# A change to a kernel

A Trainium2 kernel in raw Bass. Each change is traced through the code before it is run; then its result is given, and at the end why.

## The inputs

From the reference program:

~~~python
kernel_name = 'mk_conv_preact_d4_conv_nhwc128_r4_9e9ab4'
~~~

The reference program's inputs, by name, type and shape:

~~~text
x: float32 [4, 32, 32, 32]
L0_conv_w_off: float32 [72, 32]
L0_conv_b_off: float32 [72]
L0_conv_w_def: float32 [32, 32, 3, 3]
L1_conv_w_qkv: float32 [32, 96]
L1_conv_b_qkv: float32 [96]
L1_conv_rpb: float32 [4, 13, 13]
L1_conv_w_proj: float32 [32, 32]
L1_conv_b_proj: float32 [32]
L2_conv_in_proj_w: float32 [128, 32]
L2_conv_conv_w: float32 [64, 4]
L2_conv_conv_b: float32 [64]
L2_conv_x_proj_w: float32 [34, 64]
L2_conv_dt_proj_w: float32 [64, 2]
L2_conv_dt_proj_b: float32 [64]
L2_conv_A_log: float32 [64, 16]
L2_conv_D: float32 [64]
L2_conv_conv_w_b: float32 [64, 4]
L2_conv_conv_b_b: float32 [64]
L2_conv_x_proj_w_b: float32 [34, 64]
L2_conv_dt_proj_w_b: float32 [64, 2]
L2_conv_dt_proj_b_b: float32 [64]
L2_conv_A_log_b: float32 [64, 16]
L2_conv_D_b: float32 [64]
L2_conv_conv_w_s: float32 [64, 4]
L2_conv_conv_b_s: float32 [64]
L2_conv_x_proj_w_s: float32 [34, 64]
L2_conv_dt_proj_w_s: float32 [64, 2]
L2_conv_dt_proj_b_s: float32 [64]
L2_conv_A_log_s: float32 [64, 16]
L2_conv_D_s: float32 [64]
L2_conv_out_proj_w: float32 [32, 64]
L3_conv_W: float32 [3, 3, 32, 64]
L3_conv_b: float32 [64]
~~~

## The kernel

This version passes the check below. Parts that the changes do not touch are left out, as marked.

~~~python
from contextlib import ExitStack
import concourse.bass as bass
from concourse import mybir
from concourse.alu_op_type import AluOpType as ALU
ACT = mybir.ActivationFunctionType
F32 = mybir.dt.float32
BF16 = mybir.dt.bfloat16
I32 = mybir.dt.int32
AX = mybir.AxisListType
P = 128
B = 4
C = 32
T = C * C
HALF = 512
BIG = 1e30
G, CG, TAPS = 4, 8, 9
PAD = 2
W1 = C + 2 * PAD
NCHK = 3
KQ = 2 * TAPS // NCHK
CHK = KQ * B * G
NH, HD, WIN = 4, 8, 7
QROWS = 4
NBLK = C // QROWS
EDGE, INNER = 2 * P, 3 * P
NSB = 4
BIASW = EDGE + INNER + EDGE
DI, NS, KC, RANK = 64, 16, 4, 2
DIRS, PAIRS = 3, 2
DP = DIRS * PAIRS
NPAR = KC + 3 + NS
SLICES = 16
CGRP, CPER = 4, 8
def key_tiles(i):
    lo, hi = max(i - 1, 0), min(i + 1, NBLK - 1)
    off = 0 if i == 0 else (EDGE if i < NBLK - 1 else EDGE + INNER)
    near = (0, EDGE) if hi - lo == 1 else (P - C * (WIN // 2), 2 * P + C * (WIN // 2))
    return list(range(lo, hi + 1)), off, near
LEAD = 4
LOOPED = {
# ... lines 41 to 45 left out
def above(n):
    return n + LEAD
class Tally:
    def __init__(self, eng, sem):
        self.eng, self.sem, self.n = eng, sem, 0
    def __call__(self, ins):
        self.n += 1
        ins.then_inc(self.sem, 1)
        return self.n
    def sync(self, n=None):
        self.eng.wait_ge(self.sem, self.n if n is None else n)
def build(nc, d, out):
    with ExitStack() as ctx:
        def sb(name, shape, dt=F32):
            return ctx.enter_context(nc.sbuf_tensor(name, shape, dt))
        def sem(name):
            return ctx.enter_context(nc.semaphore(name))
        ps = ctx.enter_context(nc.psum_tensor("ps", [P, 8, HALF], F32))
        def bank2(i):
            return ps[:, i:i + 2, :].rearrange("p a n -> p (a n)")
        x0 = sb("x0", [P, T])
        x1 = sb("x1", [P, T])
        x1t = sb("x1t", [P, T])
        x2t = sb("x2t", [P, T])
        x3t = sb("x3t", [P, T])
# ... lines 71 to 77 left out
        w_attn = sb("w_attn", [P, 4, P])
        b_attn = sb("b_attn", [P, 4])
        w_in = sb("w_in", [P, 4, P])
        w_xp = sb("w_xp", [P, DIRS, 2, 3, 2, NS])
        w_xd = sb("w_xd", [P, DIRS, 2, RANK])
        xp_raw = sb("xp_raw", [P, DIRS, RANK + 2 * NS])
        w_dt = sb("w_dt", [2 * RANK, DIRS, P])
        w_out = sb("w_out", [P, PAIRS, P])
        par = sb("par", [P, DIRS, NPAR])
        a_col = sb("a_col", [P, DIRS, PAIRS, NS])
        d_col = sb("d_col", [P, DIRS, PAIRS])
# ... lines 89 to 93 left out
        ARENA = 40300
        arena = sb("arena", [P, ARENA])
        class Carve:
            def __init__(self):
                self.at = 0
# ... lines 99 to 113 left out
        cv = Carve()
        w_off = cv(TAPS, 2, B, G, CG)
        w_off_raw = cv(TAPS * 2, G)
        w_def = cv(TAPS, P)
# ... lines 118 to 129 left out
        cv = Carve()
        cv.at = TAPS * 2 * P + TAPS * 2 * G + TAPS * P + 2 * TAPS * 2 + 3 * C + 9 * W1 * W1
# ... lines 132 to 143 left out
        cv = Carve()
# ... lines 145 to 157 left out
        cv.at = absd_at
        bias_late = cv(2, BIASW)
        bias = [x2t[:, 0:BIASW], x3t[:, 0:BIASW], bias_late[:, 0], bias_late[:, 1]]
        cv = Carve()
        zs = cv(PAIRS, T)
        u = cv(DIRS, PAIRS, T)
        delta = cv(DP, T)
        du = cv(DP, T)
        split_b = cv(DP, T, dt=BF16, rows=96)
        split_c = cv(DP, T, dt=BF16, rows=96)
        sel = cv(NS, P, dt=BF16, rows=96)
        da = cv(2, T)
        dbu = cv(2, T)
        hs = cv(2, T)
        c_sb = cv(2, T)
        hc = cv(2, T)
        xs = cv(2, T + KC - 1)
        dt_raw = x0[0:2 * RANK, :]
        acc_c = da
        res96 = dbu
        mid96 = hs
        sp = [c_sb, hc]
        RING = 4
        hs_ring = [hs[:, 0], hs[:, 1], xs[:, 0, 0:T], xs[:, 1, 0:T]]
        c_ring = [c_sb[:, 0], c_sb[:, 1], x1[:], x1t[:]]
        hc_ring = [hc[:, 0], hc[:, 1], x3t[:], xn[:]]
        cv = Carve()
        WP = C + 2
# ... lines 186 to 198 left out
        NU = 2
# ... lines 200 to 205 left out
        xn_rows = nc.dram_tensor("xn_rows", (P, C, C), F32, kind="Internal").ap()
        rpb_pad = nc.dram_tensor("rpb_pad", (NH, 13, C, C), F32, kind="Internal").ap()
        s_ld = {k: sem("ld_" + k) for k in
                ("x", "off", "def", "attn", "mamba", "conv", "pad", "rpb", "fill", "bias", "sel", "b4",
                 "ot", "rows")}
        s_zero = sem("weights_zeroed")
        v_own, a_own, g_own = sem("vector_own"), sem("scalar_own"), sem("gpsimd_own")
        s = {}
        def S(name):
            if name not in s:
                s[name] = sem(name)
            return s[name]
        OFF_LOADS = 16 * (B * (1 + G) + 3)
        FAR_LOADS = 16 * (G + G + 2 + 1 + B * G)
        ATTN_LOADS = 16 * (B * 8 + 1)
        MAMBA_LOADS = 16 * (4 * 3 + 6 + B + 1)
        NT = 2 * CGRP
        units = [(n, i) for n in range(NH) for i in range(NBLK)]
        NUNIT = len(units)
        LAG_TURN, LAG_COPY, LAG_PV = 2, 3, 4
        def pexp_buffer(t):
            i = units[t][1]
            return NSB if i == 0 else (NSB + 1 if i == NBLK - 1 else t % NSB)
        block = ctx.enter_context(nc.Block())
        @block.sync
        def _(eng):
            eng.dma_start(x0[:], d["x"]).then_inc(s_ld["x"], 16)
            eng.dma_start(ones_b[:], d["c_ones"]).then_inc(s_ld["x"], 16)
            eng.dma_start(ident[:], d["c_ident"]).then_inc(s_ld["x"], 16)
# ... lines 235 to 268 left out
            for p in range(PAIRS):
                for j in range(2):
# ... lines 271 to 273 left out
                    for part in range(2):
                        eng.dma_start(w_in[q, 2 * part + p, r], d["win"][:, DI * part:DI * part + DI]).then_inc(s_ld["mamba"], 16)
                    eng.dma_start(w_out[r, p, q], d["wout"]).then_inc(s_ld["mamba"], 16)
            for j in range(2):
                r = slice(DI * j, DI * j + DI)
                eng.dma_start(xp_raw[r], d["xproj"]).then_inc(s_ld["mamba"], 16)
                eng.dma_start(par[r], d["par"]).then_inc(s_ld["mamba"], 16)
                eng.dma_start(w_dt[RANK * j:RANK * j + RANK, :, r], d["dtw"]).then_inc(s_ld["mamba"], 16)
            for b in range(B):
                q = slice(C * b, C * b + C)
                eng.dma_start(b_conv[q], d["bconv"]).then_inc(s_ld["mamba"], 16)
            eng.dma_start(ycol[:], d["c_ycol"]).then_inc(s_ld["mamba"], 16)
            eng.wait_ge(s_ld["rpb"], 16 * NH * (2 * lo + 1))
            eng.wait_ge(S("far"), 1)
            for n in range(NH):
                eng.dma_start(bias[n], d["c_far"][0:1, 0:BIASW].to_broadcast([P, BIASW])).then_inc(s_ld["fill"], 16)
            eng.wait_ge(s_ld["fill"], 16 * NH)
            for r in range(QROWS):
                q = slice(C * r, C * r + C)
# ... lines 293 to 316 left out
            for b in range(B):
                eng.wait_ge(S("ot_b"), above(b + 1))
                eng.dma_start(ot[C * b:C * b + C, :], ot_b[0:C, b, :]).then_inc(s_ld["ot"], 16)
                eng.dma_start(os[C * b:C * b + C, :], ot_b[C:2 * C, b, :]).then_inc(s_ld["ot"], 16)
            eng.wait_ge(S("x2t"), 1)
            eng.dma_start(sel, d["c_sel"].rearrange("p (n m) -> p n m", m=P)).then_inc(s_ld["sel"], 16)
            eng.wait_ge(S("x3t"), 1)
            eng.wait_ge(S("conv_cleared"), 1)
            for b in range(B):
                q = slice(C * b, C * b + C)
                eng.dma_start(w_conv[q, :, :, q].rearrange("p t a n -> p (t a) n"),
                              d["wconv"].rearrange("c t a n -> c (t a) n")).then_inc(s_ld["conv"], 16)
            for q in range(2):
                eng.dma_start(grid[:, q, :], d["c_grid"][q:q + 1, :].to_broadcast([P, T])).then_inc(s_ld["conv"], 16)
            eng.dma_start(selc, d["c_selc"].rearrange("p (g q m) -> p g q m", g=CGRP, q=2)).then_inc(s_ld["b4"], 16)
            eng.dma_start(chsel, d["c_chsel"].rearrange("p (b n) -> p b n", b=B)).then_inc(s_ld["b4"], 16)
            for q in range(2):
                for k, part in enumerate((chi, cmid, clo)):
# ... lines 335 to 344 left out
        def _(pe):
            for name in LOOPED["tensor"].split():
                pe.sem_inc(S(name), LEAD)
            def mm(o, l, r, start=True, stop=True, **k):
                return pe.matmul(o, l, r, start=start, stop=stop, **k)
            def halves(dst, lhs, rhs, start=True, stop=True):
                for h in range(2):
                    last = mm(dst[:, HALF * h:HALF * h + HALF], lhs, rhs(h), start, stop)
                return last
# ... lines 354 to 358 left out
            def rows(kind, ky, kx, h):
                r0 = ky + 1 + 16 * h
                return img[:, kind, r0:r0 + 16, kx + 1:kx + 1 + C]
            pe.wait_ge(S("w_off"), B)
            pe.wait_ge(S("img"), 1)
            def offsets(k):
                if k:
                    pe.wait_ge(S("hats"), 4 * k)
                for q in range(2):
                    last = halves(bank2(2 * q), w_off[:, k, q].rearrange("p b g c -> p (b g c)"),
                                  lambda h: img[:, IMG_0, PAD + 16 * h:PAD + 16 * h + 16, PAD:PAD + C])
                last.then_inc(S("off"), 1)
# ... lines 371 to 430 left out
            def scores(b, t):
                n, i = units[t]
                if i == 0:
                    pe.wait_ge(S("qz"), above(b * NH + (n + 1)))
                pe.wait_ge(S("neg"), above(b * NUNIT + (t - 2 if t >= 3 else t - 1)))
                tiles, _, (lo, hi) = key_tiles(i)
                mm(ps[:, (0, 1, 6)[t % 3], lo:hi], qz[:, n % 2, P * i:P * i + P],
                   kt[:, P * tiles[0] + lo:P * tiles[0] + hi]).then_inc(S("sc"), 1)
            def pt_done(b, t):
                pe.wait_ge(S("pt_a" if t % 2 else "pt_v"), above(b * (NUNIT // 2) + (t // 2 + 1)))
            def turn(b, t):
                tiles, _, _ = key_tiles(units[t % NUNIT][1])
                pe.wait_ge(S("pexp"), above(b * NUNIT + (t + 1)))
                pt_done(b, t - 3 if t % NUNIT >= 3 else t - 2)
                for c in range(len(tiles)):
                    last = pe.transpose(ps[:, (2, 3, 7)[t % NUNIT % 3], P * c:P * c + P],
                                        pexp[:, pexp_buffer(t % NUNIT), P * c:P * c + P], ident[:])
                last.then_inc(S("turned"), 1)
            def values(b, t):
                n, i = units[t % NUNIT]
                tiles, _, _ = key_tiles(i)
                if t == 0:
                    pe.wait_ge(S("vz"), above(b + 1))
                    pe.wait_ge(S("ot_b"), above(b))
                pt_done(b, t)
                for c, tile in enumerate(tiles):
                    last = mm(ps[0:2 * C, 4 + i // 4, P * (i % 4):P * (i % 4) + P], vz[:, tile, n].rearrange("p a c -> p (a c)"),
                              pt[:, t % NSB, P * c:P * c + P], start=(n == 0 and i % 4 == 0 and c == 0),
                              stop=(n == NH - 1 and c == len(tiles) - 1), skip_group_check=True)
                last.then_inc(S("pv"), 1)
            def attend(b, first):
                for t in range(NUNIT):
                    scores(b, t)
                    if t >= LAG_TURN or not first:
                        turn(b, t - LAG_TURN)
                    if t >= LAG_PV or not first:
                        values(b, t - LAG_PV)
# ... lines 468 to 471 left out
                if t < LAG_TURN:
                    turn(B, t - LAG_TURN)
                values(B, t - LAG_PV)
            pe.wait_ge(S("attended"), 1)
            halves(bank2(0), w_attn[:, 3], lambda h: ot[:, HALF * h:HALF * h + HALF]).then_inc(S("proj"), 1)
            pe.wait_ge(s_ld["mamba"], MAMBA_LOADS)
            pe.wait_ge(S("xn3"), 1)
            for m in range(4):
                halves(bank2(2 * m), w_in[:, m], lambda h: xn[:, HALF * h:HALF * h + HALF]).then_inc(S("xz"), 1)
            pe.wait_ge(S("w_xp"), 14)
            pe.wait_ge(S("xs"), DP)
            for t in range(DP):
                dr, p = divmod(t, PAIRS)
                pe.wait_ge(S("u"), t + 1)
                if t:
                    pe.wait_ge(S("bc_read"), 2 * t)
                for w in range(2):
                    halves(bank2(2 * w)[0:96], w_xp[:, dr, w].rearrange("p s j n -> p (s j n)"),
                           lambda h: u[:, dr, p, HALF * h:HALF * h + HALF]).then_inc(S("bc"), 1)
                halves(bank2(4)[0:2 * RANK], w_xd[:, dr].rearrange("p j r -> p (j r)"),
                       lambda h: u[:, dr, p, HALF * h:HALF * h + HALF]).then_inc(S("dtr"), 1)
                pe.wait_ge(S("dtr_copied"), t + 1)
                if t:
                    pe.wait_ge(S("relu_dt"), t)
                    pe.wait_ge(S("e_dt"), t)
                halves(bank2(6), w_dt[:, dr], lambda h: dt_raw[:, HALF * h:HALF * h + HALF]).then_inc(S("dtf"), 1)
            pe.wait_ge(s_ld["sel"], 16)
            pe.wait_ge(S("du"), DP)
            def spread(t, n):
                pe.wait_ge(S("dbu"), above(t * NS + (n - 1)))
                for h in range(2):
                    last = mm(ps[:, 2 * (n % 2) + h, :], sel[:, n], split_b[:, t, HALF * h:HALF * h + HALF])
                last.then_inc(S("b_rep"), 1)
                pe.wait_ge(S("c_copied"), above(t * NS + n))
                for h in range(2):
                    last = mm(ps[:, 4 + h, :], sel[:, n], split_c[:, t, HALF * h:HALF * h + HALF])
                last.then_inc(S("c_rep"), 1)
            def collect(t, n):
                pe.wait_ge(S("hc"), above(t * NS + (n + 1)))
                if n == 0:
                    pe.wait_ge(S("y_read"), above(t))
                for h in range(2):
                    last = mm(ps[:, 6 + h, :], ident[:], hc_ring[n % RING][:, HALF * h:HALF * h + HALF],
                              start=(n == 0), stop=(n == NS - 1))
                last.then_inc(S("y_acc"), 1)
            def states(t, more):
                for n in range(NS):
                    if n + AHEAD < NS:
                        spread(t, n + AHEAD)
                    elif more:
                        spread(t + 1, n + AHEAD - NS)
                    collect(t, n)
            AHEAD = 3
# ... lines 525 to 552 left out
                def spread4(t):
                    g, h = divmod(t, 2)
                    pe.wait_ge(S("abs"), above(j * NT + t - 1))
                    for q in range(2):
                        last = mm(ps[:, 2 * (t % 2) + q, :], selc[:, g, q], crow[:, j, HALF * h:HALF * h + HALF])
                    last.then_inc(S("crep"), 1)
                def sample(t):
                    g, h = divmod(t, 2)
                    if h == 0:
                        pe.wait_ge(S("stat"), above(j * (2 * CGRP) + (2 * g + 2)))
                    pe.wait_ge(S("nhat"), above(j * NT + (t + 1)))
                    pe.wait_ge(S("prod"), above(j * NT + t - 1))
                    mm(ps[:, 4 + t % 2, :], xstat[:, g % 2].rearrange("p b x -> p (b x)"),
                       nhat[:, t % 2, 0, :]).then_inc(S("rowmix"), 1)
                def gather(t):
                    g, h = divmod(t, 2)
                    pe.wait_ge(S("prod"), above(j * NT + (t + 1)))
                    mm(ps[:, 6 + h, :], ostat[:, g % 2].rearrange("p b c -> p (b c)"),
                       prod[:, t % 2, :], start=False, stop=False, skip_group_check=True).then_inc(S("gath"), 1)
# ... lines 572 to 583 left out
        def _(ve):
            for name in LOOPED["vector"].split():
                ve.sem_inc(S(name), LEAD)
            own = Tally(ve, v_own)
            def tt(o, a, b, op):
                return ve.tensor_tensor(o, a, b, op)
            for w in (w_def, w_attn[:], w_in[:], w_out[:], w_dt[:]):
                last = ve.memset(w, 0.0)
            last.then_inc(s_zero, 1)
            own(ve.memset(img[:, IMG_0], 0.0))
            x3 = x0[:].rearrange("p (h w) -> p h w", w=C)
            xc3 = xc.rearrange("p (h w) -> p h w", w=C)
            ve.wait_ge(s_ld["x"], 48)
            ve.tensor_reduce(small[:, 0:C], x3.rearrange("p h w -> p w h"), AX.X, ALU.add).then_inc(S("sum1"), 1)
            ve.wait_ge(S("mean1"), 1)
            own(tt(xc3, x3, ps[:, 6, 0:C].unsqueeze(1).to_broadcast([P, C, C]), ALU.subtract))
            own.sync()
            own(tt(sq, xc, xc, ALU.mult))
            own.sync()
            ve.tensor_reduce(small[:, C:2 * C], sq.rearrange("p (h w) -> p w h", w=C), AX.X, ALU.add).then_inc(S("sum2"), 1)
            ve.wait_ge(S("var1"), 1)
            ve.tensor_scalar(stat1[:, 0], ps[:, 7, 0:C], 1e-5, None, ALU.add).then_inc(S("var1e"), 1)
# ... lines 606 to 611 left out
            def shifted(kind, dy, dx, r0=1, r1=W1 - 1):
                return img[:, kind, r0 + dy:r1 + dy, 1 + dx:W1 - 1 + dx]
# ... lines 614 to 624 left out
                def im(kind):
                    return img[:, kind, ky + 1:ky + 1 + C, kx + 1:kx + 1 + C]
                def square(a):
                    return a.rearrange("p (h w) -> p h w", w=C)
# ... lines 629 to 693 left out
            def normalize(x, name):
                for h in range(2):
                    own(ve.bn_stats(small[:, 8 + 6 * h:14 + 6 * h], x[:, HALF * h:HALF * h + HALF]))
                own.sync()
                own(ve.bn_aggr(small[:, 20:22], small[:, 8:20]))
                own.sync()
                ve.tensor_scalar(small[:, 22:23], small[:, 21:22], 1e-5, None, ALU.add).then_inc(S(name + "_var"), 1)
                ve.wait_ge(S(name + "_std"), 1)
                own(ve.reciprocal(small[:, 24:25], small[:, 23:24]))
                own.sync()
                ve.tensor_scalar(xn[:], x[:], small[:, 20:21], small[:, 24:25], ALU.subtract, ALU.mult).then_inc(S(name), 1)
# ... lines 705 to 710 left out
            def place_values(b):
                ve.wait_ge(S("pv"), above(b * NUNIT))
                ve.wait_ge(s_zero, 1)
                for n in range(NH):
                    last = ve.tensor_copy(vz[:, :, n, 0, HD * n:HD * n + HD], vt[:, :, bass.ds(b * C + HD * n, HD)])
                last.then_inc(S("vz"), 1)
            def mask_q(b, n):
                ve.wait_ge(S("sc"), above(b * NUNIT + NBLK * (n - 1) if n else 0))
                ve.tensor_scalar(qz[:, n % 2], qt, qmask[:, bass.ds(b * NH + n, 1)], None, ALU.mult).then_inc(S("qz"), 1)
            def copy_turned(b, t):
                w = P * len(key_tiles(units[t % NUNIT][1])[0])
                ve.wait_ge(S("turned"), above(b * NUNIT + (t + 1)))
                ve.wait_ge(S("pv"), above(b * NUNIT + (t - NSB + 1)))
                ve.tensor_copy(pt[:, t % NSB, 0:w], ps[:, (2, 3, 7)[t % NUNIT % 3], 0:w]).then_inc(S("pt_v"), 1)
# ... lines 725 to 753 left out
            own.sync()
            ve.tensor_scalar(ot, ot, b_attn[:, 2:3], None, ALU.add).then_inc(S("attended"), 1)
            ve.wait_ge(S("proj"), 1)
            ve.scalar_tensor_tensor(out=x2t[:], in0=bank2(0), scalar=b_attn[:, 3:4], in1=x1t[:], op0=ALU.add, op1=ALU.add).then_inc(S("x2t"), 1)
            ve.wait_ge(S("x2t"), 1)
            normalize(x2t, "xn3")
            ve.wait_ge(s_ld["mamba"], MAMBA_LOADS)
            own(ve.memset(xs[:, :, 0:KC - 1], 0.0))
            ve.wait_ge(S("xz"), 2)
            own.sync()
            for t in range(DP):
                dr, p = divmod(t, PAIRS)
                src = bank2(2 * p)
                dst = xs[:, t % 2, KC - 1:KC - 1 + T]
                if dr == 1:
                    src = src[:, ::-1]
                elif dr == 2:
                    dst = dst.rearrange("p (m s) -> p m s", s=SLICES)
                    src = src.rearrange("p (s m) -> p m s", s=SLICES)
                ve.tensor_copy(dst, src).then_inc(S("xs"), 1)
                ve.wait_ge(S("xs"), t + 1)
                a = acc_c[:, t % 2]
                if t >= 2:
                    ve.wait_ge(S("u"), t - 1)
                own(ve.tensor_scalar(a, xs[:, t % 2, 0:T], par[:, dr, 0:1], par[:, dr, KC:KC + 1], ALU.mult, ALU.add))
                for k in range(1, KC):
                    own.sync()
                    last = ve.scalar_tensor_tensor(out=a, in0=xs[:, t % 2, k:k + T], scalar=par[:, dr, k:k + 1], in1=a,
                                                   op0=ALU.mult, op1=ALU.add)
                    if k < KC - 1:
                        own(last)
                last.then_inc(S("conv1d"), 1)
                ve.wait_ge(S("conv1d"), t + 1)
            for t in range(DP):
                dr, p = divmod(t, PAIRS)
                for w, dst in enumerate((split_b, split_c)):
                    ve.wait_ge(S("hi"), 2 * t + w + 1)
                    if t:
                        own.sync()
                    r96 = res96[0:96, w]
                    tt(r96, bank2(2 * w)[0:96], dst[:, t], ALU.subtract).then_inc(S("bc_read"), 1)
                    ve.wait_ge(S("bc_read"), 2 * t + w + 1)
                    own(ve.tensor_copy(dst[32:64, t], r96[32:64]))
                    mid = mid96[64:96, w, 0:T // 2].bitcast(BF16)
                    own(ve.tensor_copy(mid, r96[64:96]))
                    own.sync()
                    own(tt(dst[64:96, t], r96[64:96], mid, ALU.subtract))
                ve.wait_ge(S("dtf"), t + 1)
                ve.wait_ge(S("e_dt"), t + 1)
                ve.tensor_scalar(delta[:, t], bank2(6), par[:, dr, KC + 1:KC + 2], 0.0, ALU.add, ALU.max).then_inc(S("relu_dt"), 1)
                ve.wait_ge(S("one_e"), t + 1)
                e, l = sp[0][:, t % 2], sp[1][:, t % 2]
                ve.scalar_tensor_tensor(out=e, in0=l, scalar=-1.0, in1=e, op0=ALU.add, op1=ALU.subtract).then_inc(S("round_e"), 1)
                ve.wait_ge(S("ln"), t + 1)
                ve.wait_ge(S("relu_dt"), t + 1)
                own(tt(delta[:, t], delta[:, t], sp[1][:, t % 2], ALU.add))
                own.sync()
                own(tt(delta[:, t], delta[:, t], sp[0][:, t % 2], ALU.subtract))
                own.sync()
                tt(du[:, t], delta[:, t], u[:, dr, p], ALU.mult).then_inc(S("du"), 1)
            ve.wait_ge(S("du"), DP)
            def inject(t, n):
                ve.wait_ge(S("b_rep"), above(t * NS + (n + 1)))
                ve.wait_ge(S("scan"), above(t * NS + (n - 1)))
                ve.wait_ge(s_zero, 1)
                tt(dbu[:, n % 2], du[:, t], bank2(2 * (n % 2)), ALU.mult).then_inc(S("dbu"), 1)
            def scan(t, n):
                ve.wait_ge(S("da"), above(t * NS + (n + 1)))
                ve.wait_ge(S("dbu"), above(t * NS + (n + 1)))
                ve.wait_ge(S("hc"), above(t * NS + (n - RING + 1)))
                ve.tensor_tensor_scan(hs_ring[n % RING], da[:, n % 2], dbu[:, n % 2], 0.0, ALU.mult, ALU.add).then_inc(S("scan"), 1)
            def read_y(t):
                ve.wait_ge(S("y_acc"), above((t + 1) * NS))
                ud = u.rearrange("p d q t -> p (d q) t")[:, t]
                ve.wait_ge(s_zero, 1)
                ve.scalar_tensor_tensor(out=ud, in0=ud, scalar=d_col[:].rearrange("p d q -> p (d q)")[:, bass.ds(t, 1)],
                                        in1=bank2(6), op0=ALU.mult, op1=ALU.add).then_inc(S("y_read"), 1)
            def states(t, first):
                inject(t, 0)
                for n in range(NS):
                    if n + 1 < NS:
                        inject(t, n + 1)
                    scan(t, n)
                    if n == 1 and not first:
                        read_y(t - 1)
# ... lines 839 to 880 left out
                def hat4(t):
                    ve.wait_ge(S("abs"), above(j * NT + (t + 1)))
                    ve.wait_ge(S("rowmix"), above(j * NT + t - 1))
                    ve.wait_ge(S("prod"), above(j * NT + t - 1))
                    ve.tensor_scalar(nhat[:, t % 2], ahat[:, t % 2], 1.0, 1.0, ALU.min, ALU.subtract).then_inc(S("nhat"), 1)
                def product(t):
                    ve.wait_ge(S("rowmix"), above(j * NT + (t + 1)))
                    ve.wait_ge(S("nhat"), above(j * NT + (t + 1)))
                    ve.wait_ge(S("gath"), above(j * NT + t - 1))
                    tt(prod[:, t % 2], ps[:, 4 + t % 2, :], nhat[:, t % 2, 1], ALU.mult).then_inc(S("prod"), 1)
# ... lines 891 to 902 left out
        def _(ac):
# ... lines 904 to 936 left out
            def root(name):
                ac.wait_ge(S(name + "_var"), 1)
                ac.activation(small[:, 23:24], small[:, 22:23], ACT.Sqrt).then_inc(S(name + "_std"), 1)
# ... lines 940 to 944 left out
            def copy_turned(b, t):
                w = P * len(key_tiles(units[t % NUNIT][1])[0])
                ac.wait_ge(S("turned"), above(b * NUNIT + (t + 1)))
                ac.wait_ge(S("pv"), above(b * NUNIT + (t - NSB + 1)))
                ac.activation(pt[:, t % NSB, 0:w], ps[:, (2, 3, 7)[t % NUNIT % 3], 0:w], ACT.Copy).then_inc(S("pt_a"), 1)
            def copy_sums(b):
                ac.wait_ge(S("pv"), above(b * NUNIT + NUNIT))
                ac.wait_ge(s_ld["attn"], ATTN_LOADS)
                ac.activation(ot_b[:, b, :], bank2(4)[0:2 * C], ACT.Copy).then_inc(S("ot_b"), 1)
            def attend(b, first):
                for t in range(NUNIT):
                    lo, hi = key_tiles(units[t][1])[2]
                    if t == LAG_PV and not first:
                        copy_sums(b - 1)
                    ac.wait_ge(S("neg"), above(b * NUNIT + (t + 1)))
                    ac.wait_ge(S("turned"), above(b * NUNIT + (t - NSB + 1)))
                    ac.activation(pexp[:, pexp_buffer(t), lo:hi], sc[:, t % NSB, lo:hi], ACT.Exp, bias=nmax[:, t % NSB:t % NSB + 1],
                                  scale=-1.0).then_inc(S("pexp"), 1)
                    if (t - LAG_COPY) % 2 and (t >= LAG_COPY or not first):
                        copy_turned(b, t - LAG_COPY)
# ... lines 965 to 969 left out
                if (t - LAG_COPY) % 2:
                    copy_turned(B, t - LAG_COPY)
            copy_sums(B - 1)
            root("xn3")
            for p in range(PAIRS):
                ac.wait_ge(S("xz"), 3 + p)
                ac.activation(zs[:, p], bank2(4 + 2 * p), ACT.Silu).then_inc(S("zs"), 1)
            for t in range(DP):
                dr, p = divmod(t, PAIRS)
                ac.wait_ge(S("conv1d"), t + 1)
                ac.activation(u[:, dr, p], acc_c[:, t % 2], ACT.Silu).then_inc(S("u"), 1)
            a_all = a_col[:].rearrange("p d q n -> p (d q n)")
            ac.wait_ge(S("a_log"), PAIRS)
            own(ac.activation(a_all, a_all, ACT.Exp))
            own.sync()
            ac.mul(a_all, a_all, -1.0).then_inc(S("a_neg"), 1)
            for t in range(DP):
                dr, p = divmod(t, PAIRS)
                for w, dst in enumerate((split_b, split_c)):
                    ac.wait_ge(S("bc"), 2 * t + w + 1)
                    ac.activation(dst[:, t], bank2(2 * w)[0:96], ACT.Copy).then_inc(S("hi"), 1)
                ac.wait_ge(S("dtr"), t + 1)
                ac.activation(dt_raw, bank2(4)[0:2 * RANK], ACT.Copy).then_inc(S("dtr_copied"), 1)
                ac.wait_ge(S("dtf"), t + 1)
                if t >= 2:
                    ac.wait_ge(S("du"), t - 1)
                e, l = sp[0][:, t % 2], sp[1][:, t % 2]
                own(ac.activation(l, bank2(6), ACT.Abs, bias=par[:, dr, KC + 1:KC + 2]))
                own.sync()
                ac.activation(e, l, ACT.Exp, scale=-1.0).then_inc(S("e_dt"), 1)
                ac.wait_ge(S("round_e"), t + 1)
                ac.activation(l, l, ACT.Ln).then_inc(S("ln"), 1)
            ac.wait_ge(S("du"), DP)
            ac.wait_ge(S("a_neg"), 1)
            with ac.Fori(0, DP) as t:
                for n in range(NS):
                    ac.wait_ge(S("scan"), above(t * NS + (n - 1)))
                    ac.wait_ge(S("a_neg"), 1)
                    ac.activation(da[:, n % 2], delta[:, t], ACT.Exp, scale=a_all[:, bass.ds(t * NS + n, 1)]).then_inc(S("da"), 1)
                    ac.wait_ge(S("c_rep"), above(t * NS + (n + 1)))
                    ac.wait_ge(S("hc"), above(t * NS + (n - RING + 1)))
                    ac.activation(c_ring[n % RING], bank2(4), ACT.Copy).then_inc(S("c_copied"), 1)
            root("xn4")
            ac.wait_ge(S("nycol"), 1)
# ... lines 1014 to 1020 left out
        def _(gp):
# ... lines 1022 to 1024 left out
            def mul(o, a, b):
                return gp.tensor_tensor(o, a, b, ALU.mult)
            def add(o, a, b):
                return gp.tensor_tensor(o, a, b, ALU.add)
            gp.wait_ge(s_ld["off"], OFF_LOADS)
            own(gp.tensor_scalar(b_off_neg, b_off, -1.0, None, ALU.mult))
            own.sync()
# ... lines 1032 to 1036 left out
                gp.tensor_copy(wo[q, :, b], w_off_raw[q].unsqueeze(3).to_broadcast([C, 2 * TAPS, G, CG])).then_inc(S("w_off"), 1)
                gp.wait_ge(S("w_off"), b + 1)
            own(gp.memset(w_xp[:], 0.0))
            own(gp.memset(w_xd[:], 0.0))
            gp.wait_ge(S("diffs"), 1)
            for k in range(TAPS):
                ky, kx = divmod(k, 3)
                def im(kind):
                    return img[:, kind, ky + 1:ky + 1 + C, kx + 1:kx + 1 + C]
                def square(a):
                    return a.rearrange("p (h w) -> p h w", w=C)
# ... lines 1048 to 1059 left out
                mul(term[:, k % 2, 1], hats[:, k % 2, 2], tmp_p[:, 1]).then_inc(S("term_m"), 1)
            gp.wait_ge(S("x1t"), 1)
            gp.memset(pexp, 0.0).then_inc(S("pexp_cleared"), 1)
            own(gp.memset(vz, 0.0))
# ... lines 1064 to 1066 left out
            last.then_inc(S("vz_cleared"), 1)
            gp.wait_ge(s_ld["mamba"], MAMBA_LOADS)
            own.sync()
            for j in range(2):
                r = slice(DI * j, DI * j + DI)
                for w in range(2):
                    raw = xp_raw[r, :, RANK + NS * w:RANK + NS * w + NS]
                    for k in range(3):
                        gp.tensor_copy(w_xp[r, :, w, k, j, :], raw).then_inc(S("w_xp"), 1)
                gp.tensor_copy(w_xd[r, :, j, :], xp_raw[r, :, 0:RANK]).then_inc(S("w_xp"), 1)
                gp.wait_ge(S("w_xp"), 7 * (j + 1))
            for p in range(PAIRS):
                own(gp.tensor_copy(d_col[:, :, p:p + 1], par[:, :, KC + 2:KC + 3]))
                gp.tensor_copy(a_col[:, :, p, :], par[:, :, KC + 3:]).then_inc(S("a_log"), 1)
            gp.tensor_scalar(nycol[:], ycol[:], -1.0, None, ALU.mult).then_inc(S("nycol"), 1)
            for t in range(DP):
                e, l = sp[0][:, t % 2], sp[1][:, t % 2]
                gp.wait_ge(S("e_dt"), t + 1)
                gp.tensor_scalar(l, e, 1.0, None, ALU.add).then_inc(S("one_e"), 1)
            gp.wait_ge(S("du"), DP)
            with gp.Fori(0, DP) as t:
                for n in range(NS):
                    gp.wait_ge(S("scan"), above(t * NS + (n + 1)))
                    gp.wait_ge(S("c_copied"), above(t * NS + (n + 1)))
                    gp.wait_ge(S("y_acc"), above(t * NS + (n - RING + 1)))
                    gp.wait_ge(S("du"), DP)
                    mul(hc_ring[n % RING], hs_ring[n % RING], c_ring[n % RING]).then_inc(S("hc"), 1)
            gp.wait_ge(S("xrow"), 1)
            gp.wait_ge(s_ld["b4"], 32)
            with gp.Fori(0, CPER) as j:
                for g in range(CGRP):
# ... lines 1098 to 1127 left out
    sel = (state[:, None, None] == np.arange(NS)[None, :, None]) & (batch[:, None, None] == (p // DI)[None, None, :])
# ... lines 1129 to 1138 left out
def laid_out(i):
    import numpy as np
    a = {k: np.asarray(v) for k, v in i.items()}
    sfx = ("", "_b", "_s")
# ... lines 1143 to 1146 left out
    m = {
# ... lines 1148 to 1154 left out
        "win": a["L2_conv_in_proj_w"].T,
        "par": np.concatenate(cols, 2),
        "xproj": np.stack([a["L2_conv_x_proj_w" + x].T for x in sfx], 1),
        "dtw": np.stack([a["L2_conv_dt_proj_w" + x].T for x in sfx], 1),
        "wout": a["L2_conv_out_proj_w"].T,
        "wconv": a["L3_conv_W"].reshape(9, C, C, 2).transpose(1, 0, 3, 2),
        "bconv": a["L3_conv_b"].reshape(C, 2),
# ... lines 1162 to 1164 left out
def kernel(**inputs):
# ... lines 1166 to 1171 left out
    for name, a in laid_out(inputs).items():
        arrays[f"in_{name}"] = a
        d[name] = nc.dram_tensor(f"in_{name}", a.shape, _mybir.dt.from_np(a.dtype), kind="ExternalInput").ap()
    out = nc.dram_tensor("out_0", (B, C, C, C), _mybir.dt.float32, kind="ExternalOutput").ap()
# ... lines 1176 to 1178 left out
~~~

## The check

Each version is built for the chip and then run in the instruction-level simulator with its race detector on. The run must end, and the outputs must be finite and agree with the reference within bounds. A version can fail by a data race, a semaphore race, a deadlock, NaN or inf, wrong values, a read of memory that it has not written, or a refusal by the build. The simulator fills memory that was never written with NaN and refuses most reads of bytes that still belong to an earlier tile.

## Change 1, to the kernel above

~~~diff
--- before.py
+++ after.py
@@ -78,10 +78,11 @@
         w_attn = sb("w_attn", [P, 4, P])
         b_attn = sb("b_attn", [P, 4])
         w_in = sb("w_in", [P, 4, P])
-        w_xp = sb("w_xp", [P, DIRS, 2, 3, 2, NS])
-        w_xd = sb("w_xd", [P, DIRS, 2, RANK])
+        w_xp = sb("w_xp", [P, DIRS, 2, 2, NS])
         xp_raw = sb("xp_raw", [P, DIRS, RANK + 2 * NS])
+        w_low = sb("w_low", [2 * RANK, DIRS, P])
         w_dt = sb("w_dt", [2 * RANK, DIRS, P])
+        w_step = sb("w_step", [P, DIRS, P])
         w_out = sb("w_out", [P, PAIRS, P])
         par = sb("par", [P, DIRS, NPAR])
         a_col = sb("a_col", [P, DIRS, PAIRS, NS])
@@ -171,12 +172,12 @@
         hs = cv(2, T)
         c_sb = cv(2, T)
         hc = cv(2, T)
-        xs = cv(2, T + KC - 1)
-        dt_raw = x0[0:2 * RANK, :]
+        xs = cv(2, T + 2 * (KC - 1))
+        xs_sliced = [v[:, 4:6].rearrange("p t n -> p (t n)")[:, 0:T + KC - 1] for v in (du, delta)]
         acc_c = da
-        res96 = dbu
-        mid96 = hs
-        sp = [c_sb, hc]
+        one_e = [c_sb[:, 0], c_sb[:, 1], hc[:, 0], hc[:, 1], hs[:, 0], hs[:, 1]]
+        rest = dbu
+        parts = [[v[:, HALF * k:HALF * k + HALF].bitcast(BF16) for k in range(2)] for v in (x1, x1t, x3t)]
         RING = 4
         hs_ring = [hs[:, 0], hs[:, 1], xs[:, 0, 0:T], xs[:, 1, 0:T]]
         c_ring = [c_sb[:, 0], c_sb[:, 1], x1[:], x1t[:]]
@@ -206,7 +207,7 @@
         xn_rows = nc.dram_tensor("xn_rows", (P, C, C), F32, kind="Internal").ap()
         rpb_pad = nc.dram_tensor("rpb_pad", (NH, 13, C, C), F32, kind="Internal").ap()
         s_ld = {k: sem("ld_" + k) for k in
-                ("x", "off", "def", "attn", "mamba", "conv", "pad", "rpb", "fill", "bias", "sel", "b4",
+                ("x", "off", "def", "attn", "mamba", "conv", "pad", "rpb", "fill", "bias", "sel", "parts", "b4",
                  "ot", "rows")}
         s_zero = sem("weights_zeroed")
         v_own, a_own, g_own = sem("vector_own"), sem("scalar_own"), sem("gpsimd_own")
@@ -218,7 +219,7 @@
         OFF_LOADS = 16 * (B * (1 + G) + 3)
         FAR_LOADS = 16 * (G + G + 2 + 1 + B * G)
         ATTN_LOADS = 16 * (B * 8 + 1)
-        MAMBA_LOADS = 16 * (4 * 3 + 6 + B + 1)
+        MAMBA_LOADS = 16 * (4 * 3 + 8 + B + 1)
         NT = 2 * CGRP
         units = [(n, i) for n in range(NH) for i in range(NBLK)]
         NUNIT = len(units)
@@ -279,6 +280,7 @@
                 eng.dma_start(xp_raw[r], d["xproj"]).then_inc(s_ld["mamba"], 16)
                 eng.dma_start(par[r], d["par"]).then_inc(s_ld["mamba"], 16)
                 eng.dma_start(w_dt[RANK * j:RANK * j + RANK, :, r], d["dtw"]).then_inc(s_ld["mamba"], 16)
+                eng.dma_start(w_low[RANK * j:RANK * j + RANK, :, r], d["xlow"]).then_inc(s_ld["mamba"], 16)
             for b in range(B):
                 q = slice(C * b, C * b + C)
                 eng.dma_start(b_conv[q], d["bconv"]).then_inc(s_ld["mamba"], 16)
@@ -320,6 +322,13 @@
                 eng.dma_start(os[C * b:C * b + C, :], ot_b[C:2 * C, b, :]).then_inc(s_ld["ot"], 16)
             eng.wait_ge(S("x2t"), 1)
             eng.dma_start(sel, d["c_sel"].rearrange("p (n m) -> p n m", m=P)).then_inc(s_ld["sel"], 16)
+            for dr in range(DIRS):
+                for k in range(3):
+                    eng.wait_ge(S(("part_hi", "part_mid", "part_lo")[k]), dr + 1)
+                    for p in range(PAIRS):
+                        for w, dst in enumerate((split_b, split_c)):
+                            r = C * (2 * p + w)
+                            eng.dma_start(dst[C * k:C * k + C, PAIRS * dr + p], parts[k][dr % 2][r:r + C]).then_inc(s_ld["parts"], 16)
             eng.wait_ge(S("x3t"), 1)
             eng.wait_ge(S("conv_cleared"), 1)
             for b in range(B):
@@ -472,29 +481,34 @@
                 if t < LAG_TURN:
                     turn(B, t - LAG_TURN)
                 values(B, t - LAG_PV)
+            pe.wait_ge(s_ld["mamba"], MAMBA_LOADS)
+            for dr in range(DIRS):
+                last = mm(ps[:, 7, P * dr:P * dr + P], w_low[:, dr], w_dt[:, dr])
+            last.then_inc(S("w_step"), 1)
             pe.wait_ge(S("attended"), 1)
             halves(bank2(0), w_attn[:, 3], lambda h: ot[:, HALF * h:HALF * h + HALF]).then_inc(S("proj"), 1)
-            pe.wait_ge(s_ld["mamba"], MAMBA_LOADS)
+            pe.wait_ge(S("w_step_copied"), 1)
             pe.wait_ge(S("xn3"), 1)
             for m in range(4):
                 halves(bank2(2 * m), w_in[:, m], lambda h: xn[:, HALF * h:HALF * h + HALF]).then_inc(S("xz"), 1)
-            pe.wait_ge(S("w_xp"), 14)
-            pe.wait_ge(S("xs"), DP)
-            for t in range(DP):
-                dr, p = divmod(t, PAIRS)
-                pe.wait_ge(S("u"), t + 1)
-                if t:
-                    pe.wait_ge(S("bc_read"), 2 * t)
-                for w in range(2):
-                    halves(bank2(2 * w)[0:96], w_xp[:, dr, w].rearrange("p s j n -> p (s j n)"),
+            pe.wait_ge(S("w_xp"), 4)
+            for dr in range(DIRS):
+                if dr < 2:
+                    pe.wait_ge(S("x_copied"), 4)
+                else:
+                    pe.wait_ge(S("rest"), 1)
+                for p in range(PAIRS):
+                    pe.wait_ge(S("u"), PAIRS * dr + p + 1)
+                    halves(bank2(2 * (dr % 2))[2 * C * p:2 * C * p + 2 * C], w_xp[:, dr].rearrange("p w j n -> p (w j n)"),
                            lambda h: u[:, dr, p, HALF * h:HALF * h + HALF]).then_inc(S("bc"), 1)
-                halves(bank2(4)[0:2 * RANK], w_xd[:, dr].rearrange("p j r -> p (j r)"),
-                       lambda h: u[:, dr, p, HALF * h:HALF * h + HALF]).then_inc(S("dtr"), 1)
-                pe.wait_ge(S("dtr_copied"), t + 1)
-                if t:
-                    pe.wait_ge(S("relu_dt"), t)
-                    pe.wait_ge(S("e_dt"), t)
-                halves(bank2(6), w_dt[:, dr], lambda h: dt_raw[:, HALF * h:HALF * h + HALF]).then_inc(S("dtf"), 1)
+                for p in range(PAIRS):
+                    if dr:
+                        pe.wait_ge(S("relu_dt"), PAIRS * (dr - 1) + p + 1)
+                    else:
+                        pe.wait_ge(S("zs"), PAIRS)
+                    halves(bank2(4 + 2 * p), w_step[:, dr],
+                           lambda h: u[:, dr, p, HALF * h:HALF * h + HALF]).then_inc(S("dtf"), 1)
+            pe.wait_ge(s_ld["parts"], 16 * DIRS * 3 * 4)
             pe.wait_ge(s_ld["sel"], 16)
             pe.wait_ge(S("du"), DP)
             def spread(t, n):
@@ -587,7 +601,7 @@
             own = Tally(ve, v_own)
             def tt(o, a, b, op):
                 return ve.tensor_tensor(o, a, b, op)
-            for w in (w_def, w_attn[:], w_in[:], w_out[:], w_dt[:]):
+            for w in (w_def, w_attn[:], w_in[:], w_out[:], w_dt[:], w_low[:]):
                 last = ve.memset(w, 0.0)
             last.then_inc(s_zero, 1)
             own(ve.memset(img[:, IMG_0], 0.0))
@@ -758,57 +772,55 @@
             ve.wait_ge(S("x2t"), 1)
             normalize(x2t, "xn3")
             ve.wait_ge(s_ld["mamba"], MAMBA_LOADS)
-            own(ve.memset(xs[:, :, 0:KC - 1], 0.0))
-            ve.wait_ge(S("xz"), 2)
-            own.sync()
-            for t in range(DP):
+            def convolve(t):
                 dr, p = divmod(t, PAIRS)
-                src = bank2(2 * p)
-                dst = xs[:, t % 2, KC - 1:KC - 1 + T]
-                if dr == 1:
-                    src = src[:, ::-1]
-                elif dr == 2:
-                    dst = dst.rearrange("p (m s) -> p m s", s=SLICES)
-                    src = src.rearrange("p (s m) -> p m s", s=SLICES)
-                ve.tensor_copy(dst, src).then_inc(S("xs"), 1)
-                ve.wait_ge(S("xs"), t + 1)
+                src = xs_sliced[p] if dr == 2 else xs[:, p]
+                at = [2 * (KC - 1) - k if dr == 1 else k for k in range(KC)]
                 a = acc_c[:, t % 2]
+                ve.wait_ge(S("x_copied"), p + 1 + (PAIRS if dr == 2 else 0))
                 if t >= 2:
                     ve.wait_ge(S("u"), t - 1)
-                own(ve.tensor_scalar(a, xs[:, t % 2, 0:T], par[:, dr, 0:1], par[:, dr, KC:KC + 1], ALU.mult, ALU.add))
+                own(ve.tensor_scalar(a, src[:, at[0]:at[0] + T], par[:, dr, 0:1], par[:, dr, KC:KC + 1], ALU.mult, ALU.add))
                 for k in range(1, KC):
                     own.sync()
-                    last = ve.scalar_tensor_tensor(out=a, in0=xs[:, t % 2, k:k + T], scalar=par[:, dr, k:k + 1], in1=a,
+                    last = ve.scalar_tensor_tensor(out=a, in0=src[:, at[k]:at[k] + T], scalar=par[:, dr, k:k + 1], in1=a,
                                                    op0=ALU.mult, op1=ALU.add)
                     if k < KC - 1:
                         own(last)
                 last.then_inc(S("conv1d"), 1)
-                ve.wait_ge(S("conv1d"), t + 1)
+            def take_rest(dr):
+                ve.wait_ge(S("part_hi"), dr + 1)
+                if dr == 2:
+                    ve.wait_ge(S("part_lo"), 1)
+                tt(rest[:, dr % 2], bank2(2 * (dr % 2)), parts[0][dr % 2], ALU.subtract).then_inc(S("rest"), 1)
+            def take_lo(dr):
+                ve.wait_ge(S("part_mid"), dr + 1)
+                if dr == 2:
+                    ve.wait_ge(s_ld["parts"], 16 * 3 * 4)
+                tt(parts[2][dr % 2], rest[:, dr % 2], parts[1][dr % 2], ALU.subtract).then_inc(S("part_lo"), 1)
+            ve.wait_ge(S("xs_cleared"), 1)
+            for t in range(DP):
+                convolve(t)
+                if t == 2:
+                    take_rest(0)
+                if t == 3:
+                    take_lo(0)
+                if t == 4:
+                    take_rest(1)
+                if t == 5:
+                    take_lo(1)
+            for t in range(DP):
+                ve.wait_ge(S("one_e"), t + 1)
+                ve.scalar_tensor_tensor(out=du[:, t], in0=one_e[t], scalar=-1.0, in1=du[:, t],
+                                        op0=ALU.add, op1=ALU.subtract).then_inc(S("round_e"), 1)
+                if t == 1:
+                    take_rest(2)
+                if t == 3:
+                    take_lo(2)
             for t in range(DP):
                 dr, p = divmod(t, PAIRS)
-                for w, dst in enumerate((split_b, split_c)):
-                    ve.wait_ge(S("hi"), 2 * t + w + 1)
-                    if t:
-                        own.sync()
-                    r96 = res96[0:96, w]
-                    tt(r96, bank2(2 * w)[0:96], dst[:, t], ALU.subtract).then_inc(S("bc_read"), 1)
-                    ve.wait_ge(S("bc_read"), 2 * t + w + 1)
-                    own(ve.tensor_copy(dst[32:64, t], r96[32:64]))
-                    mid = mid96[64:96, w, 0:T // 2].bitcast(BF16)
-                    own(ve.tensor_copy(mid, r96[64:96]))
-                    own.sync()
-                    own(tt(dst[64:96, t], r96[64:96], mid, ALU.subtract))
-                ve.wait_ge(S("dtf"), t + 1)
-                ve.wait_ge(S("e_dt"), t + 1)
-                ve.tensor_scalar(delta[:, t], bank2(6), par[:, dr, KC + 1:KC + 2], 0.0, ALU.add, ALU.max).then_inc(S("relu_dt"), 1)
-                ve.wait_ge(S("one_e"), t + 1)
-                e, l = sp[0][:, t % 2], sp[1][:, t % 2]
-                ve.scalar_tensor_tensor(out=e, in0=l, scalar=-1.0, in1=e, op0=ALU.add, op1=ALU.subtract).then_inc(S("round_e"), 1)
-                ve.wait_ge(S("ln"), t + 1)
-                ve.wait_ge(S("relu_dt"), t + 1)
-                own(tt(delta[:, t], delta[:, t], sp[1][:, t % 2], ALU.add))
-                own.sync()
-                own(tt(delta[:, t], delta[:, t], sp[0][:, t % 2], ALU.subtract))
+                ve.wait_ge(S("ln_less"), t + 1)
+                own(tt(delta[:, t], delta[:, t], one_e[t], ALU.add))
                 own.sync()
                 tt(du[:, t], delta[:, t], u[:, dr, p], ALU.mult).then_inc(S("du"), 1)
             ve.wait_ge(S("du"), DP)
@@ -970,35 +982,55 @@
                 if (t - LAG_COPY) % 2:
                     copy_turned(B, t - LAG_COPY)
             copy_sums(B - 1)
+            ac.wait_ge(S("w_step"), 1)
+            ac.activation(w_step[:].rearrange("p d n -> p (d n)"), ps[:, 7, 0:DIRS * P], ACT.Copy).then_inc(S("w_step_copied"), 1)
             root("xn3")
+            for p in range(PAIRS):
+                ac.wait_ge(S("xz"), 1 + p)
+                ac.activation(xs[:, p, KC - 1:KC - 1 + T], bank2(2 * p), ACT.Copy).then_inc(S("x_copied"), 1)
+            for p in range(PAIRS):
+                ac.activation(xs_sliced[p][:, KC - 1:].rearrange("p (m s) -> p m s", s=SLICES),
+                              bank2(2 * p).rearrange("p (s m) -> p m s", s=SLICES), ACT.Copy).then_inc(S("x_copied"), 1)
             for p in range(PAIRS):
                 ac.wait_ge(S("xz"), 3 + p)
                 ac.activation(zs[:, p], bank2(4 + 2 * p), ACT.Silu).then_inc(S("zs"), 1)
-            for t in range(DP):
+            def part_hi(dr):
+                ac.wait_ge(S("bc"), PAIRS * (dr + 1))
+                if dr == 2:
+                    ac.wait_ge(s_ld["parts"], 16 * 3 * 4)
+                ac.activation(parts[0][dr % 2], bank2(2 * (dr % 2)), ACT.Copy).then_inc(S("part_hi"), 1)
+            def part_mid(dr):
+                ac.wait_ge(S("rest"), dr + 1)
+                ac.activation(parts[1][dr % 2], rest[:, dr % 2], ACT.Copy).then_inc(S("part_mid"), 1)
+            def step_size(t):
                 dr, p = divmod(t, PAIRS)
-                ac.wait_ge(S("conv1d"), t + 1)
-                ac.activation(u[:, dr, p], acc_c[:, t % 2], ACT.Silu).then_inc(S("u"), 1)
+                ac.wait_ge(S("dtf"), t + 1)
+                own(ac.activation(du[:, t], bank2(4 + 2 * p), ACT.Abs, bias=par[:, dr, KC + 1:KC + 2]))
+                ac.activation(delta[:, t], bank2(4 + 2 * p), ACT.Relu, bias=par[:, dr, KC + 1:KC + 2]).then_inc(S("relu_dt"), 1)
+            for dr in range(DIRS):
+                for p in range(PAIRS):
+                    t = PAIRS * dr + p
+                    ac.wait_ge(S("conv1d"), t + 1)
+                    ac.activation(u[:, dr, p], acc_c[:, t % 2, ::-1] if dr == 1 else acc_c[:, t % 2], ACT.Silu).then_inc(S("u"), 1)
+                if dr:
+                    part_mid(dr - 1)
+                part_hi(dr)
+                for p in range(PAIRS):
+                    step_size(PAIRS * dr + p)
             a_all = a_col[:].rearrange("p d q n -> p (d q n)")
             ac.wait_ge(S("a_log"), PAIRS)
             own(ac.activation(a_all, a_all, ACT.Exp))
             own.sync()
             ac.mul(a_all, a_all, -1.0).then_inc(S("a_neg"), 1)
             for t in range(DP):
-                dr, p = divmod(t, PAIRS)
-                for w, dst in enumerate((split_b, split_c)):
-                    ac.wait_ge(S("bc"), 2 * t + w + 1)
-                    ac.activation(dst[:, t], bank2(2 * w)[0:96], ACT.Copy).then_inc(S("hi"), 1)
-                ac.wait_ge(S("dtr"), t + 1)
-                ac.activation(dt_raw, bank2(4)[0:2 * RANK], ACT.Copy).then_inc(S("dtr_copied"), 1)
-                ac.wait_ge(S("dtf"), t + 1)
-                if t >= 2:
-                    ac.wait_ge(S("du"), t - 1)
-                e, l = sp[0][:, t % 2], sp[1][:, t % 2]
-                own(ac.activation(l, bank2(6), ACT.Abs, bias=par[:, dr, KC + 1:KC + 2]))
-                own.sync()
-                ac.activation(e, l, ACT.Exp, scale=-1.0).then_inc(S("e_dt"), 1)
+                own(ac.activation(du[:, t], du[:, t], ACT.Exp, scale=-1.0))
+                own.sync()
+                ac.activation(one_e[t], du[:, t], ACT.Copy, bias=1.0).then_inc(S("one_e"), 1)
+                if t == 2:
+                    part_mid(2)
+            for t in range(DP):
                 ac.wait_ge(S("round_e"), t + 1)
-                ac.activation(l, l, ACT.Ln).then_inc(S("ln"), 1)
+                ac.activation(one_e[t], one_e[t], ACT.Ln).then_inc(S("ln"), 1)
             ac.wait_ge(S("du"), DP)
             ac.wait_ge(S("a_neg"), 1)
             with ac.Fori(0, DP) as t:
@@ -1037,7 +1069,6 @@
                 gp.tensor_copy(wo[q, :, b], w_off_raw[q].unsqueeze(3).to_broadcast([C, 2 * TAPS, G, CG])).then_inc(S("w_off"), 1)
                 gp.wait_ge(S("w_off"), b + 1)
             own(gp.memset(w_xp[:], 0.0))
-            own(gp.memset(w_xd[:], 0.0))
             gp.wait_ge(S("diffs"), 1)
             for k in range(TAPS):
                 ky, kx = divmod(k, 3)
@@ -1070,19 +1101,19 @@
             for j in range(2):
                 r = slice(DI * j, DI * j + DI)
                 for w in range(2):
-                    raw = xp_raw[r, :, RANK + NS * w:RANK + NS * w + NS]
-                    for k in range(3):
-                        gp.tensor_copy(w_xp[r, :, w, k, j, :], raw).then_inc(S("w_xp"), 1)
-                gp.tensor_copy(w_xd[r, :, j, :], xp_raw[r, :, 0:RANK]).then_inc(S("w_xp"), 1)
-                gp.wait_ge(S("w_xp"), 7 * (j + 1))
+                    gp.tensor_copy(w_xp[r, :, w, j, :], xp_raw[r, :, RANK + NS * w:RANK + NS * w + NS]).then_inc(S("w_xp"), 1)
+                gp.wait_ge(S("w_xp"), 2 * (j + 1))
             for p in range(PAIRS):
                 own(gp.tensor_copy(d_col[:, :, p:p + 1], par[:, :, KC + 2:KC + 3]))
                 gp.tensor_copy(a_col[:, :, p, :], par[:, :, KC + 3:]).then_inc(S("a_log"), 1)
             gp.tensor_scalar(nycol[:], ycol[:], -1.0, None, ALU.mult).then_inc(S("nycol"), 1)
+            gp.wait_ge(S("x2t"), 1)
+            for v in (xs[:, :, 0:KC - 1], xs[:, :, KC - 1 + T:], xs_sliced[0][:, 0:KC - 1]):
+                own(gp.memset(v, 0.0))
+            gp.memset(xs_sliced[1][:, 0:KC - 1], 0.0).then_inc(S("xs_cleared"), 1)
             for t in range(DP):
-                e, l = sp[0][:, t % 2], sp[1][:, t % 2]
-                gp.wait_ge(S("e_dt"), t + 1)
-                gp.tensor_scalar(l, e, 1.0, None, ALU.add).then_inc(S("one_e"), 1)
+                gp.wait_ge(S("ln"), t + 1)
+                gp.tensor_tensor(one_e[t], one_e[t], du[:, t], ALU.subtract).then_inc(S("ln_less"), 1)
             gp.wait_ge(S("du"), DP)
             with gp.Fori(0, DP) as t:
                 for n in range(NS):
@@ -1155,6 +1186,7 @@
         "win": a["L2_conv_in_proj_w"].T,
         "par": np.concatenate(cols, 2),
         "xproj": np.stack([a["L2_conv_x_proj_w" + x].T for x in sfx], 1),
+        "xlow": np.stack([a["L2_conv_x_proj_w" + x][0:RANK] for x in sfx], 1),
         "dtw": np.stack([a["L2_conv_dt_proj_w" + x].T for x in sfx], 1),
         "wout": a["L2_conv_out_proj_w"].T,
         "wconv": a["L3_conv_W"].reshape(9, C, C, 2).transpose(1, 0, 3, 2),
~~~

### Trace

1. The hunks, in order.
- Buffers: `w_xp` shrinks to `[P, DIRS, 2, 2, NS]`, `w_xd` goes, and `w_low` and `w_step` arrive.
- Arena: `xs` gets 2*(1024+6) columns. `xs_sliced` aliases `du[:, 4:6]` and `delta[:, 4:6]`. `one_e` aliases c_sb, hc, hs, `rest` aliases dbu, and `parts` is a bf16 view of x1, x1t, x3t.
- Semaphores: DMA semaphore `parts`; `MAMBA_LOADS` goes from 6 to 8.
- Sync: `w_low` loads, and 36 DMAs from `parts` to `split_b`/`split_c`.
- PE: weight product into bank 7, `bc` into bank2(0)/bank2(2), `dtf` into bank2(4)/bank2(6).
- Vector: `convolve`, `take_rest`, `take_lo`, `round_e`, final `du`.
- Scalar: `w_step` copy, `x_copied`, `part_hi`, `part_mid`, `step_size`, one_e, Ln.
- GpSimd: fewer weight copies, four memsets, `ln_less`.
- Host: `xlow`.

2. Space. The changed carve in words is zs 2048, u/delta/du 18432, the splits 6144, sel 1024, da/dbu/hs/c_sb/hc 10240 and xs 2060: 39948, under 40300. Outside the arena the growth is 192+384+384-576-12 = 372 words, 1488 bytes. The full total cannot be formed from the printed lines.

3. Weight product. Each `j` issues four loads, so 8 in all matches the constant. `xlow` is (2, 3, 64), the shape of `w_low[2j:2j+2, :, r]`. `w_low.T @ w_dt` is [in channel, out channel], a correct stationary operand.
Is bank 7 free? Its last transpose is t=29. `values` for 29 waits `pt_a` for t=29, so its reader is done. Three `start=True` matmuls on disjoint columns clear bits, not data, by the Trainium skill's PSUM page, and nothing accumulates. `pe.wait_ge(S("w_step_copied"), 1)` precedes bank2(6) in `xz`. Closed.

4. Convolution. For dr=1, out[j] = sum w[k]·x[j+3-k], which is xs column j+6-k, and `at` gives 6-k. The highest column is 6+1024 = 1030, the exact width. The result is reversed by `::-1` in the Silu. GpSimd zeroes columns 0:3 and 1027:1030 and the two sliced heads; the vector engine waits `xs_cleared`. Each Q7 core takes its instructions in turn and completion needs all cores, so the last memset covers the earlier ones.
Can `step_size` overwrite the sliced inputs early? It writes du[4] and delta[4] first at t=4, after scalar has issued u(5), which waits `conv1d` 6; both sliced reads are over. Closed.

5. Deadlock, first trips. Vector convolves 0, 1, 2, with u(0) available after conv1d 1. `take_rest(0)` needs part_hi 1, which needs bc 2, which needs u 2. Scalar then runs step_size(0), (1), fed by PE after zs 2. u(3) needs conv1d 4, issued after take_rest(0). `take_lo(0)` needs part_mid 1, which follows u(3). The dr=1 trip repeats this. At dr=2, PE waits `rest` 1 and u 5, 6, all reached. Scalar's `part_mid(2)` after one_e 3 needs rest 3, issued by vector after one_e 2. No cycle.

6. Bank reuse. bank2(0) at dr=2 is rewritten after `rest` 1, and take_rest(0) itself waited part_hi 1, so both readers are done. bank2(4+2p) is rewritten after relu_dt, which follows Abs in scalar's FIFO. The later `spread` waits `du` 6. Output partitions 64p to 64p+63 start at legal column tiles. Closed.

7. Softplus. one_e = fl(1+e), du = (one_e-1)-e, and delta = relu + (ln - du), the earlier formula. Abs then Exp on du is covered by `own.sync()` after the a_all Exp, whose count includes the six Abs. Exp to Copy has its own sync. GpSimd reads du after `ln`, which waited `round_e`. The final `delta` write follows Ln, later in scalar's FIFO than Relu. Whether Copy accepts `bias=1.0` in the builder is not printed; the Trainium skill's ScalarE page allows an immediate bias.

8. Layout of the pieces. bc row 64p+32w+16j+n holds part w; the DMA takes rows 32(2p+w) onwards into `dst[32k:32k+32]`, the order j, n that `sel` used before. `rest` slot 0 is rewritten by take_rest(2) after part_lo 1 and part_hi 3, past both readers. Closed.

9. DMA count. The total is 3*3*4 = 36 DMAs, 576, PE's wait. The intermediate waits are `ac.wait_ge(s_ld["parts"], 16 * 3 * 4)` in part_hi(2), and the same 192 in take_lo(2). They protect `parts[k][0]`, still being read by the 12 DMAs of dr=0, from the dr=2 rewrite. Can other increments meet 192?
The sync queue, after issuing the dr=0 lo DMAs, waits only `part_hi` 2 before issuing the four dr=1 hi DMAs, then `part_mid` 2 for four more. No wait on `parts` stands between. Scalar runs part_hi(1) and part_mid(1) before part_hi(2), so up to eight dr=1 DMAs may be in flight at that wait, and the lo ones follow `part_lo` 2. They increment the same semaphore: up to 20*16 = 320 is available against 192.

10. Does queue order rescue the count? The Trainium skill's DMA page says completion is not FIFO per issuing engine, and that two in-flight DMAs sharing a semaphore let the later one's engine increments fill the count. So 192 may be reached with a dr=0 DMA unfinished, and `part_hi(2)` may overwrite x1[:, 0:512] while it is read. The suspicion stands. The scan's reuse of x1, x1t, x3t is safe, because PE waits the full 576 first.

11. Weighing. Arithmetic, banks, lifetimes and progress close. The one open fault is the partial wait for 192 on `parts`, which dr=1 increments can also meet; the unordered overwrite is its consequence. The wait itself is met first, so a semaphore race is forecast. The remaining chance of passing is that the detector treats DMAs of one queue as ordered.

Verdict before the run: it fails with a semaphore race (chance of passing: 36 in 100).

### Result

The version failed with a semaphore race.

~~~text
SemaphoreRace: Activation (I-4283) waits for semaphore $111 ld_parts >= 192, which can be met by SP (I-286) (incremented it to 16), SP (I-287) (incremented it to 32), SP (I-288) (incremented it to 48), SP (I-289) (incremented it to 64), SP (I-291) (incremented it to 80), SP (I-292) (incremented it to 96), SP (I-293) (incremented it to 112), SP (I-294) (incremented it to 128), SP (I-296) (incremented it to 144), SP (I-297) (incremented it to 160), SP (I-298) (incremented it to 176), SP (I-299) (incremented it to 192) and also by SP (I-297) (incremented it to 160), SP (I-298) (incremented it to 176), SP (I-299) (incremented it to 192), SP (I-301) (incremented it to 208), SP (I-302) (incremented it to 224), SP (I-303) (incremented it to 240), SP (I-304) (incremented it to 256), SP (I-306) (incremented it to 272), SP (I-307) (incremented it to 288), SP (I-308) (incremented it to 304), SP (I-
~~~

## Trying a fix

Steps 9 and 10 found it. SP I-286 to I-299 are the twelve `dr` = 0 copies; I-301 onwards are later `parts` copies, which can also meet Activation's 192 in `part_hi(2)`. The message is cut after I-308. Vector's same 192 in `take_lo(2)` shares the fault.

~~~diff
--- before.py
+++ after.py
@@ -324,4 +324,6 @@
             eng.dma_start(sel, d["c_sel"].rearrange("p (n m) -> p n m", m=P)).then_inc(s_ld["sel"], 16)
             for dr in range(DIRS):
+                if dr == 1:
+                    eng.wait_ge(s_ld["parts"], 16 * 3 * 4)
                 for k in range(3):
                     eng.wait_ge(S(("part_hi", "part_mid", "part_lo")[k]), dr + 1)
~~~

At the new sync wait only twelve copies have been issued, so 192 needs all of them. Every later increment follows those counted, which makes both consumer waits exact. No cycle arises, since the twelve copies need nothing beyond `part_lo` 1, already reached. PE's 576 still counts all 36. The main risk is a fault in the later softplus or scan that this race hid, or a bound on values. Chance of passing: 83 in 100.

The patched version passed the check.

The pass confirms that the wait before the `dr == 1` copies cures the shared count for both reuse waits; the patched version was not run on a chip. It adds more order than needed: the `dr` = 1 copies use the other slot of `parts`, yet their overlap with unfinished `dr` = 0 copies is given up. No other partial `parts` wait is printed, and the feared later fault did not appear.

## Why change 1 failed

The deciding rule is on the Trainium skill's DMA page: completion is not FIFO per issuing engine, so DMAs in flight on one semaphore can fill each other's count. Among DMAs on one semaphore, an increment outside the count is harmless only when it is ordered after the wait or after the increments counted. Before the change Scalar and Vector wrote `split_b` and `split_c` themselves, under `hi` and `bc_read`. A chip could be harmed, since the page reports stale data from such shared counts. The overwrite itself was not run.

The trace in hindsight. Step 9 decided it by asking which other increments can meet 192, and step 10 supplied the completion rule.

Two linked numbers in step 9 are false: "up to eight dr=1 DMAs" and "up to 20*16 = 320 is available against 192". The `dr=1` lo DMAs wait for `part_lo` 2, which needs `part_mid` 2. Scalar issues `part_mid(1)` before `part_hi(2)`, so those four can also be in flight or finished while the wait stands. The bounds are twelve DMAs and 24*16 = 384; the finding is unaffected. Step 4 also misnames the highest column read of `xs`: 1030 is the exclusive end of the slice, and the highest column is 1029. The slice still fits.

The result settles step 11's doubt: the checker does not take the semaphore increments of these DMAs of one queue as ordered. The pass of the patched version also settles, for the simulator, step 7's doubt over `bias=1.0` on Copy, and that the layout fits, which step 2 could not total.

To carry over. When a double-buffered slot is released by a partial count on a DMA semaphore, check whether the next slot's DMAs can already be raising that semaphore. If they can, give each slot's batch its own semaphore and wait for its full total, or, at the cost of their overlap, hold the next batch until the first has landed.
